# Re-spreading the hosted feed-forward work of a batch's last chunk over the next batch's cross-attention, self-attention and middle phases, with the matching weight-piece ring

A Trainium2 kernel in raw Bass, reviewed for correctness before it was run.

## The reference

~~~python
import numpy as np
import jax
import jax.numpy as jnp
def _softmax(x, axis=-1):
    return jax.nn.softmax(x, axis=axis)
def _gelu(x):
    return jax.nn.gelu(x, approximate=True)
def _silu(x):
    return jax.nn.silu(x)
def _sigmoid(x):
    return jax.nn.sigmoid(x)
def _layernorm(x, axis=-1, eps=1e-05):
    m = jnp.mean(x, axis=axis, keepdims=True)
    v = jnp.var(x, axis=axis, keepdims=True)
    return (x - m) / jnp.sqrt(v + eps)
def _scatter_add(tgt, idx, src, axis=0):
    return tgt.at[idx].add(src)
def _segment_sum(src, seg, n):
    return jax.ops.segment_sum(src, seg, n)
kernel_name = 'mk_xattn_seq_d2_seqx_r2_cbe095'
def setup_inputs(seed: int=0):
    np.random.seed(seed)
    _w = jnp.asarray
    def _rec_inputs():
        import jax
        import jax.numpy as jnp
        _rk = jax.random.key(seed)
        x = -0.0005207 + 1.001 * jax.random.normal(jax.random.fold_in(_rk, 1), (4, 1024, 512), jnp.float32)
        _lenS = 1024 - jax.random.randint(jax.random.fold_in(_rk, 7), (4,), 0, max(1, 1024 // 4) + 1, jnp.int32)
        _lenS2 = 64 - jax.random.randint(jax.random.fold_in(_rk, 8), (4,), 0, max(1, 64 // 4) + 1, jnp.int32)
        _ctx_1024P = jax.random.normal(jax.random.fold_in(_rk, 11), (4, 16, 512), jnp.float32)
        _ctx_1024c = jax.random.dirichlet(jax.random.fold_in(_rk, 511), 0.3 * jnp.ones((16,), jnp.float32), (4, 64))
        _ctx_1024t = jnp.einsum('bsk,bkd->bsd', _ctx_1024c, _ctx_1024P)
        _ctx_1024t = _ctx_1024t * jax.lax.rsqrt(jnp.mean(jnp.square(_ctx_1024t)) + 1e-12) * 0.953939
        ctx_1024 = -0.000514642 + 1.00011 * (_ctx_1024t + 0.3 * jax.random.normal(jax.random.fold_in(_rk, 611), (4, 64, 512), jnp.float32))
        fside_Bx16xSxS2_0 = -1.47943e-05 + 1.00017 * jax.random.normal(jax.random.fold_in(_rk, 12), (4, 16, 1024, 64), jnp.float32)
        return (x, ctx_1024, fside_Bx16xSxS2_0)
    x, ctx_1024, fside_Bx16xSxS2_0 = _rec_inputs()
    def _L0_xattn_setup():
        import jax, jax.numpy as jnp
        import numpy as np
        N_HEADS = 16
        D_MODEL = 512
        D_K = 64
        D_V = 64
        LN_EPS = 1e-06
        key = jax.random.key(seed)
        ks = jax.random.split(key, 16)
        B, L, D = (4, 256, D_MODEL)
        s = 1.0 / np.sqrt(D)
        return {'q': jax.random.normal(ks[0], (B, L, D), jnp.float32), 'k': jax.random.normal(ks[1], (B, L, D), jnp.float32), 'v': jax.random.normal(ks[2], (B, L, D), jnp.float32), 'bias': jax.random.normal(ks[3], (B, N_HEADS, L, L), jnp.float32), 'graph_attn_bias': jax.random.normal(ks[4], (B, N_HEADS, L, L), jnp.float32), 'wq': jax.random.normal(ks[5], (D, N_HEADS * D_K), jnp.float32) * s, 'bq': jnp.zeros((N_HEADS * D_K,), jnp.float32), 'wk': jax.random.normal(ks[6], (D, N_HEADS * D_K), jnp.float32) * s, 'bk': jnp.zeros((N_HEADS * D_K,), jnp.float32), 'wv': jax.random.normal(ks[7], (D, N_HEADS * D_V), jnp.float32) * s, 'bv': jnp.zeros((N_HEADS * D_V,), jnp.float32), 'wo': jax.random.normal(ks[8], (N_HEADS * D_V, D), jnp.float32) * s, 'bo': jnp.zeros((D,), jnp.float32), 'ln_g': jnp.ones((D,), jnp.float32), 'ln_b': jnp.zeros((D,), jnp.float32)}
    _L0_xattn_all = _L0_xattn_setup()
    _L0_xattn_in = {k: v for k, v in _L0_xattn_all.items() if k in ('wq', 'bq', 'wk', 'bk', 'wv', 'bv', 'wo', 'bo', 'ln_g', 'ln_b')}
    del _L0_xattn_all
    def _L1_xattn_setup():
        import jax, jax.numpy as jnp
        import numpy as np
        B, N, M, D, H = (2, 1024, 77, 512, 16)
        DH = D // H
        SCALE = DH ** (-0.5)
        EPS = 1e-05
        def _round_ste(x):
            return x + jax.lax.stop_gradient(jnp.round(x) - x)
        def _fq(x, delta, zp, n_bits):
            xi = _round_ste(x / delta) + zp
            xq = jnp.clip(xi, 0.0, 2.0 ** n_bits - 1.0)
            return (xq - zp) * delta
        def _ln(x, g, b):
            mu = jnp.mean(x, -1, keepdims=True)
            var = jnp.var(x, -1, keepdims=True)
            return (x - mu) * jax.lax.rsqrt(var + EPS) * g + b
        def _attn(x, ctx, wq, wk, wv, wo, bo, dq, dk, dv, dw):
            b, n, _ = x.shape
            m = ctx.shape[1]
            q = (x @ wq).reshape(b, n, H, DH).transpose(0, 2, 1, 3)
            k = (ctx @ wk).reshape(b, m, H, DH).transpose(0, 2, 1, 3)
            v = (ctx @ wv).reshape(b, m, H, DH).transpose(0, 2, 1, 3)
            sim = jnp.einsum('bhid,bhjd->bhij', _fq(q, dq, 128.0, 8), _fq(k, dk, 128.0, 8)) * SCALE
            attn = jax.nn.softmax(sim, axis=-1)
            out = jnp.einsum('bhij,bhjd->bhid', _fq(attn, dw, 0.0, 8), _fq(v, dv, 128.0, 8))
            out = out.transpose(0, 2, 1, 3).reshape(b, n, D)
            return out @ wo + bo
        key = jax.random.key(seed)
        ks = jax.random.split(key, 16)
        w = lambda k, s: jax.random.normal(k, s, jnp.float32) * 0.02
        d = lambda v: jnp.full((1,), v, jnp.float32)
        return {'x': jax.random.normal(ks[0], (B, N, D), jnp.float32), 'context': jax.random.normal(ks[1], (B, M, D), jnp.float32), 'ln1_g': jnp.ones((D,), jnp.float32), 'ln1_b': jnp.zeros((D,), jnp.float32), 'ln2_g': jnp.ones((D,), jnp.float32), 'ln2_b': jnp.zeros((D,), jnp.float32), 'ln3_g': jnp.ones((D,), jnp.float32), 'ln3_b': jnp.zeros((D,), jnp.float32), 'a1_wq': w(ks[2], (D, D)), 'a1_wk': w(ks[3], (D, D)), 'a1_wv': w(ks[4], (D, D)), 'a1_wo': w(ks[5], (D, D)), 'a1_bo': jnp.zeros((D,), jnp.float32), 'a2_wq': w(ks[6], (D, D)), 'a2_wk': w(ks[7], (D, D)), 'a2_wv': w(ks[8], (D, D)), 'a2_wo': w(ks[9], (D, D)), 'a2_bo': jnp.zeros((D,), jnp.float32), 'ff_w1': w(ks[10], (D, 8 * D)), 'ff_b1': jnp.zeros((8 * D,), jnp.float32), 'ff_w2': w(ks[11], (4 * D, D)), 'ff_b2': jnp.zeros((D,), jnp.float32), 'd_q1': d(0.02), 'd_k1': d(0.02), 'd_v1': d(0.02), 'd_w1': d(1.0 / 255.0), 'd_q2': d(0.02), 'd_k2': d(0.02), 'd_v2': d(0.02), 'd_w2': d(1.0 / 255.0)}
    _L1_xattn_all = _L1_xattn_setup()
    _L1_xattn_in = {k: v for k, v in _L1_xattn_all.items() if k in ('ln1_g', 'ln1_b', 'ln2_g', 'ln2_b', 'ln3_g', 'ln3_b', 'a1_wq', 'a1_wk', 'a1_wv', 'a1_wo', 'a1_bo', 'a2_wq', 'a2_wk', 'a2_wv', 'a2_wo', 'a2_bo', 'ff_w1', 'ff_b1', 'ff_w2', 'ff_b2', 'd_q1', 'd_k1', 'd_v1', 'd_w1', 'd_q2', 'd_k2', 'd_v2', 'd_w2')}
    del _L1_xattn_all
    return {'x': x, 'ctx_1024': ctx_1024, 'fside_Bx16xSxS2_0': fside_Bx16xSxS2_0, 'L0_xattn_wq': _L0_xattn_in['wq'], 'L0_xattn_bq': _L0_xattn_in['bq'], 'L0_xattn_wk': _L0_xattn_in['wk'], 'L0_xattn_bk': _L0_xattn_in['bk'], 'L0_xattn_wv': _L0_xattn_in['wv'], 'L0_xattn_bv': _L0_xattn_in['bv'], 'L0_xattn_wo': _L0_xattn_in['wo'], 'L0_xattn_bo': _L0_xattn_in['bo'], 'L0_xattn_ln_g': _L0_xattn_in['ln_g'], 'L0_xattn_ln_b': _L0_xattn_in['ln_b'], 'L1_xattn_ln1_g': _L1_xattn_in['ln1_g'], 'L1_xattn_ln1_b': _L1_xattn_in['ln1_b'], 'L1_xattn_ln2_g': _L1_xattn_in['ln2_g'], 'L1_xattn_ln2_b': _L1_xattn_in['ln2_b'], 'L1_xattn_ln3_g': _L1_xattn_in['ln3_g'], 'L1_xattn_ln3_b': _L1_xattn_in['ln3_b'], 'L1_xattn_a1_wq': _L1_xattn_in['a1_wq'], 'L1_xattn_a1_wk': _L1_xattn_in['a1_wk'], 'L1_xattn_a1_wv': _L1_xattn_in['a1_wv'], 'L1_xattn_a1_wo': _L1_xattn_in['a1_wo'], 'L1_xattn_a1_bo': _L1_xattn_in['a1_bo'], 'L1_xattn_a2_wq': _L1_xattn_in['a2_wq'], 'L1_xattn_a2_wk': _L1_xattn_in['a2_wk'], 'L1_xattn_a2_wv': _L1_xattn_in['a2_wv'], 'L1_xattn_a2_wo': _L1_xattn_in['a2_wo'], 'L1_xattn_a2_bo': _L1_xattn_in['a2_bo'], 'L1_xattn_ff_w1': _L1_xattn_in['ff_w1'], 'L1_xattn_ff_b1': _L1_xattn_in['ff_b1'], 'L1_xattn_ff_w2': _L1_xattn_in['ff_w2'], 'L1_xattn_ff_b2': _L1_xattn_in['ff_b2'], 'L1_xattn_d_q1': _L1_xattn_in['d_q1'], 'L1_xattn_d_k1': _L1_xattn_in['d_k1'], 'L1_xattn_d_v1': _L1_xattn_in['d_v1'], 'L1_xattn_d_w1': _L1_xattn_in['d_w1'], 'L1_xattn_d_q2': _L1_xattn_in['d_q2'], 'L1_xattn_d_k2': _L1_xattn_in['d_k2'], 'L1_xattn_d_v2': _L1_xattn_in['d_v2'], 'L1_xattn_d_w2': _L1_xattn_in['d_w2']}
def reference(x, ctx_1024, fside_Bx16xSxS2_0, L0_xattn_wq, L0_xattn_bq, L0_xattn_wk, L0_xattn_bk, L0_xattn_wv, L0_xattn_bv, L0_xattn_wo, L0_xattn_bo, L0_xattn_ln_g, L0_xattn_ln_b, L1_xattn_ln1_g, L1_xattn_ln1_b, L1_xattn_ln2_g, L1_xattn_ln2_b, L1_xattn_ln3_g, L1_xattn_ln3_b, L1_xattn_a1_wq, L1_xattn_a1_wk, L1_xattn_a1_wv, L1_xattn_a1_wo, L1_xattn_a1_bo, L1_xattn_a2_wq, L1_xattn_a2_wk, L1_xattn_a2_wv, L1_xattn_a2_wo, L1_xattn_a2_bo, L1_xattn_ff_w1, L1_xattn_ff_b1, L1_xattn_ff_w2, L1_xattn_ff_b2, L1_xattn_d_q1, L1_xattn_d_k1, L1_xattn_d_v1, L1_xattn_d_w1, L1_xattn_d_q2, L1_xattn_d_k2, L1_xattn_d_v2, L1_xattn_d_w2):
    import jax
    import jax.numpy as jnp
    def _L0_xattn_ref(q, k, v, bias, graph_attn_bias, wq, bq, wk, bk, wv, bv, wo, bo, ln_g, ln_b):
        import jax, jax.numpy as jnp
        import numpy as np
        N_HEADS = 16
        D_MODEL = 512
        D_K = 64
        D_V = 64
        LN_EPS = 1e-06
        B, Lq, D = q.shape
        H, dk, dv = (N_HEADS, D_K, D_V)
        residual = q
        qh = (q @ wq + bq).reshape(B, Lq, H, dk).transpose(0, 2, 1, 3)
        kh = (k @ wk + bk).reshape(B, k.shape[1], H, dk).transpose(0, 2, 1, 3)
        vh = (v @ wv + bv).reshape(B, v.shape[1], H, dv).transpose(0, 2, 1, 3)
        scores = jnp.einsum('bhqd,bhkd->bhqk', qh / np.sqrt(dk).astype(qh.dtype), kh)
        scores = scores + bias + graph_attn_bias
        weights = jax.nn.softmax(scores, axis=-1)
        ctx = jnp.einsum('bhqk,bhkd->bhqd', weights, vh)
        ctx = ctx.transpose(0, 2, 1, 3).reshape(B, Lq, H * dv)
        out = ctx @ wo + bo + residual
        mu = jnp.mean(out, axis=-1, keepdims=True)
        var = jnp.var(out, axis=-1, keepdims=True)
        out = (out - mu) * jax.lax.rsqrt(var + LN_EPS) * ln_g + ln_b
        return out
    def _L1_xattn_ref(x, context, ln1_g, ln1_b, ln2_g, ln2_b, ln3_g, ln3_b, a1_wq, a1_wk, a1_wv, a1_wo, a1_bo, a2_wq, a2_wk, a2_wv, a2_wo, a2_bo, ff_w1, ff_b1, ff_w2, ff_b2, d_q1, d_k1, d_v1, d_w1, d_q2, d_k2, d_v2, d_w2):
        import jax, jax.numpy as jnp
        import numpy as np
        B, N, M, D, H = (2, 1024, 77, 512, 16)
        DH = D // H
        SCALE = DH ** (-0.5)
        EPS = 1e-05
        def _round_ste(x):
            return x + jax.lax.stop_gradient(jnp.round(x) - x)
        def _fq(x, delta, zp, n_bits):
            xi = _round_ste(x / delta) + zp
            xq = jnp.clip(xi, 0.0, 2.0 ** n_bits - 1.0)
            return (xq - zp) * delta
        def _ln(x, g, b):
            mu = jnp.mean(x, -1, keepdims=True)
            var = jnp.var(x, -1, keepdims=True)
            return (x - mu) * jax.lax.rsqrt(var + EPS) * g + b
        def _attn(x, ctx, wq, wk, wv, wo, bo, dq, dk, dv, dw):
            b, n, _ = x.shape
            m = ctx.shape[1]
            q = (x @ wq).reshape(b, n, H, DH).transpose(0, 2, 1, 3)
            k = (ctx @ wk).reshape(b, m, H, DH).transpose(0, 2, 1, 3)
            v = (ctx @ wv).reshape(b, m, H, DH).transpose(0, 2, 1, 3)
            sim = jnp.einsum('bhid,bhjd->bhij', _fq(q, dq, 128.0, 8), _fq(k, dk, 128.0, 8)) * SCALE
            attn = jax.nn.softmax(sim, axis=-1)
            out = jnp.einsum('bhij,bhjd->bhid', _fq(attn, dw, 0.0, 8), _fq(v, dv, 128.0, 8))
            out = out.transpose(0, 2, 1, 3).reshape(b, n, D)
            return out @ wo + bo
        h1 = _ln(x, ln1_g, ln1_b)
        x = _attn(h1, h1, a1_wq, a1_wk, a1_wv, a1_wo, a1_bo, d_q1, d_k1, d_v1, d_w1) + x
        h2 = _ln(x, ln2_g, ln2_b)
        x = _attn(h2, context, a2_wq, a2_wk, a2_wv, a2_wo, a2_bo, d_q2, d_k2, d_v2, d_w2) + x
        h3 = _ln(x, ln3_g, ln3_b)
        hg = h3 @ ff_w1 + ff_b1
        a, g = jnp.split(hg, 2, axis=-1)
        x = a * jax.nn.gelu(g, approximate=False) @ ff_w2 + ff_b2 + x
        return x
    x = _L0_xattn_ref(x, ctx_1024, ctx_1024, fside_Bx16xSxS2_0, fside_Bx16xSxS2_0, L0_xattn_wq, L0_xattn_bq, L0_xattn_wk, L0_xattn_bk, L0_xattn_wv, L0_xattn_bv, L0_xattn_wo, L0_xattn_bo, L0_xattn_ln_g, L0_xattn_ln_b)
    x = _L1_xattn_ref(x, ctx_1024, L1_xattn_ln1_g, L1_xattn_ln1_b, L1_xattn_ln2_g, L1_xattn_ln2_b, L1_xattn_ln3_g, L1_xattn_ln3_b, L1_xattn_a1_wq, L1_xattn_a1_wk, L1_xattn_a1_wv, L1_xattn_a1_wo, L1_xattn_a1_bo, L1_xattn_a2_wq, L1_xattn_a2_wk, L1_xattn_a2_wv, L1_xattn_a2_wo, L1_xattn_a2_bo, L1_xattn_ff_w1, L1_xattn_ff_b1, L1_xattn_ff_w2, L1_xattn_ff_b2, L1_xattn_d_q1, L1_xattn_d_k1, L1_xattn_d_v1, L1_xattn_d_w1, L1_xattn_d_q2, L1_xattn_d_k2, L1_xattn_d_v2, L1_xattn_d_w2)
    return x
_drawn_inputs = setup_inputs
def setup_inputs(seed=0):
    import zlib
    import numpy as np
    out = dict(_drawn_inputs(seed))
    spreads = {'L0_xattn_bq': (0.0, 0.1),
     'L0_xattn_bk': (0.0, 2.0),
     'L0_xattn_bv': (0.0, 0.1),
     'L0_xattn_bo': (0.0, 0.1),
     'L0_xattn_ln_g': (1.0, 0.2),
     'L0_xattn_ln_b': (0.0, 0.1),
     'L1_xattn_ln1_g': (1.0, 0.6),
     'L1_xattn_ln1_b': (0.0, 0.8),
     'L1_xattn_ln2_g': (1.0, 0.6),
     'L1_xattn_ln2_b': (0.0, 2.0),
     'L1_xattn_ln3_g': (1.0, 0.6),
     'L1_xattn_ln3_b': (0.0, 2.0),
     'L1_xattn_a1_bo': (0.0, 0.476),
     'L1_xattn_a2_bo': (0.0, 0.509),
     'L1_xattn_ff_b1': (0.0, 0.8),
     'L1_xattn_ff_b2': (0.0, 0.476)}
    factors = {'L1_xattn_a1_wq': 8.0,
     'L1_xattn_a1_wk': 8.0,
     'L1_xattn_a1_wv': 8.0,
     'L1_xattn_a1_wo': 8.0,
     'L1_xattn_a2_wq': 17.911,
     'L1_xattn_a2_wk': 6.815}
    for name, (base, spread) in spreads.items():
        noise = np.random.default_rng([zlib.crc32(name.encode()), seed]).standard_normal(out[name].shape)
        drawn = base * np.exp(spread * noise) if base else spread * noise
        out[name] = jnp.asarray(drawn.astype(out[name].dtype))
    for name, factor in factors.items():
        out[name] = (out[name] * factor).astype(out[name].dtype)
    return out
~~~

## The kernel before

This version passed the check below.

Parts that the change does not touch are left out, as marked.

~~~python
from contextlib import ExitStack
import concourse.bass as bass
from concourse import mybir
F32 = mybir.dt.float32
F32R = mybir.dt.float32r
BF16 = mybir.dt.bfloat16
FP16 = mybir.dt.float16
ALU = mybir.AluOpType
ACT = mybir.ActivationFunctionType
AX = mybir.AxisListType.X
P = 128
B, S, D = 4, 1024, 512
SC = 64
H = 16
DK0, DH = 64, 32
CH = 512
NC = S // CH
NT = CH // P
KT = D // P
PAIRS = H // 2
HG = H // 4
FF = 2048
FT = FF // P
KEYT = S // P
UNITS = HG * NT * 4
CHUNKS = B * NC
STEPS0 = 2 * NT
ROUND = 12582912.0
HALF = 1024.0
EPS0, EPS1 = 1e-6, 1e-5
Q_LOW, Q_HIGH = -128.0, 127.0
W_HIGH = 255.0
F_ORDER = ("g0", "a0", "g1", "d0", "a1", "g2", "d1", "a2", "g3", "d2", "a3", "d3")
F_STEPS = [(g[0], int(g[1]), i) for g in F_ORDER for i in range(4)]
F_AT = {step: k for k, step in enumerate(F_STEPS)}
NF = len(F_STEPS)
PIECES = 2 * len(F_ORDER)
F_RING = 3
PIECE_END = [4 * (v // 2) + (3 if F_ORDER[v // 2][0] == "d" else 2 * (v % 2) + 1) for v in range(PIECES)]
LAG_T = 5
A_SLOTS = 18
A_TAIL = 12
S_SLOTS = UNITS + LAG_T + 2
M_SLOTS = 23
class Plan:
    def __init__(self, ends, late=range(0)):
        self.ends = ends
        self.late = late
def host_quarters(in_A, in_S, m_slots):
    ends = []
    for c in range(NC if in_A else 0):
        for s in range(A_SLOTS):
            ends.append(4 * in_A * c + (4 if s < A_TAIL else (12, 19, 26, 32)[min(s - A_TAIL, 3)]))
    first, start = 4 * NC * in_A, len(ends)
    for s in range(S_SLOTS):
        ends.append(min(first + 4 * in_S, first + 4 * in_S * (s + 1) // (S_SLOTS - 1)))
    for s in range(M_SLOTS):
        ends.append(first + 4 * in_S + 4 * sum(1 for m in m_slots if m <= s))
    assert ends[-1] == 4 * NF
    return Plan(ends, range(start, start + S_SLOTS))
FROM_S = host_quarters(0, 28, [s for s in range(M_SLOTS) if s not in (16, 21, 22)])
FROM_A = host_quarters(8, 18, (0, 1, 2, 3, 4, 6, 10, 11, 12, 13, 15, 17, 19, 21))
ALONE = Plan([4 * (k + 1) for k in range(NF)])
def begins_in_A(n):
    return n % NC == NC - 1 and n < CHUNKS - 1
def host_plan(n):
    return FROM_A if begins_in_A(n) else FROM_S
def steps_ending(plan, i):
    if not 0 <= i < len(plan.ends):
        return range(0)
    return range(plan.ends[i - 1] // 4 if i else 0, plan.ends[i] // 4)
LAG_HIGH, LAG_LOW, LAG_KEEP = 2, 3, 4
def steps_due(plan, lag, i):
    def ended(i):
        last = max(j - (lag if j in plan.late else 1) for j in range(i - lag, i + 1))
        last = min(last, len(plan.ends) - 1)
        return plan.ends[last] // 4 if last >= 0 else 0
    return range(ended(i - 1), ended(i))
def pieces_due(plan, lag, i):
    return [v + F_RING for k in steps_due(plan, lag, i) for v in range(PIECES - F_RING) if PIECE_END[v] == k]
def piece_order():
    slot, nth, last, count, latest = {}, {}, {}, [0] * 4, [None] * 4
    for n in range(CHUNKS):
        for v in range(PIECES):
            if begins_in_A(n):
                i = (3, 2)[v % 2] if v < 8 else (v - 8) % 3
            else:
                i = (v + 1) % 3
            count[i] += n > 0
            slot[n, v], nth[n, v], last[n, v] = i, count[i], latest[i]
            latest[i] = (n, v)
    return slot, nth, last, {key: after for after, key in last.items() if key is not None}
MIXED = ("M0", "N0", "M1", "N1")
FIRST = [(0, "q1"), (0, "k1"), (0, "v1")]
def split_on_chip(key):
    return key[1] in MIXED or key in FIRST
def block_order():
    order, slot = [], {}
    for b in range(B):
        first = [(NC * b + c, name) for c in range(NC) for name in ("M0", "N0", "M1", "N1", "q1", "k1", "v1")]
        later = [(NC * b + c, name) for c in range(NC) for name in ("o1", "q2", "o2")]
        for i, key in enumerate(first):
            slot[key] = (1, 0, 2)[i % 3]
        for key in later:
            slot[key] = 1 if key[1] == "q2" else 0
        order += first + later
    landed, count = {}, [0] * 3
    for key in order:
        count[slot[key]] += 16 if split_on_chip(key) else 32
        landed[key] = count[slot[key]]
    return order, slot, landed
BLOCKS, SLOT, LANDED = block_order()
PIECE_SLOT, PIECE_NTH, PIECE_LAST, PIECE_NEXT = piece_order()
KEPT = {"q1": 0, "k1": 1, "v1": 2, "o1": 3, "q2": 4, "o2": 5}
PREP = ["o1", "q2", "o2"]
PREP_IN = {0: ["o1"], 1: ["q2", "o2"]}
def mixed_row(key):
    n, name = key
    return (0 if name[0] == "M" else 8) + B * int(name[1]) + n // NC
def occupant_before(key):
    same = [k for k in BLOCKS[:BLOCKS.index(key)] if SLOT[k] == SLOT[key]]
    return same[-1] if same else None
def bank_fills():
    first = [("ctxT", i) for i in range(2)] + [("k0", q) for q in range(4)]
    first += [("wqT", m) for m in range(PAIRS)] + [("crow", q, h) for q in range(4) for h in range(2)]
    first += [("M", 0, j, q, h) for j in range(KT) for q in range(2) for h in range(2)] + [("v0", q) for q in range(4)]
    first += [("M", 1, j, q, h) for j in range(KT) for q in range(2) for h in range(2)]
    first += [("N", m, g, h) for m in range(PAIRS) for g in range(2) for h in range(2)]
    first += [("k2", i) for i in range(2)] + [("v2", i) for i in range(2)]
    fills = [(*key, n % 8) for n, key in enumerate(first)]
    for b in range(B):
        for n in range(NC * b, NC * b + NC):
            fills += [("xT", n, k, 2 + k) for k in range(KT)]
            for i in range(STEPS0):
                fills += [("s0", n, i, 0), ("p0T", n, i, 1)]
            fills += [("o0", n, t, 2 + t) for t in range(NT)]
            fills += [("h1T", n, k, k) for k in range(KT)]
            fills += [("q1", n, m, (4, 5, 0, 1)[m]) for m in range(HG)]
            fills += [("k1", n, m, 2 + m) for m in range(HG)]
            fills += [("v1", n, t, t) for t in range(NT)]
        for n in range(NC * b, NC * b + NC):
            fills += [("s1", n, u, 2 * ((u + n) % 2)) for u in range(UNITS)]
            fills += [("p1T", n, u, 4) for u in range(UNITS)]
            fills += [("a1", n, hg, 5) for hg in range(HG)]
            fills += [("o1", n, t, t % 2) for t in range(NT)]
            fills += [("h2T", n, k, 2 + k) for k in range(KT)]
            fills += [("q2", n, m, m) for m in range(HG)]
            for t in range(NT):
                fills += [("s2", n, t, (4, 2)[t % 2]), ("p2T", n, t, 0), ("a2", n, t, 1)]
# ... lines 150 to 158 left out
FILL = bank_fills()
ORDER = {key: n for n, key in enumerate(FILL)}
EARLY_CONSTS = ("L0_xattn_bk", "L0_xattn_bq", "L0_xattn_bv")
N_CONST = 6 + 7 + 8
SPLITS = ["k0a", "k0b", "v0a", "v0b", "o0a", "o0b", "k2", "v2"]
RAWS = ["k0a", "k0b", "q0a", "q0b", "v0a", "v0b", "o0a", "o0b", "k2", "v2"]
N_RAW = 3
SPLIT_END = {"k0a": ("k0", 1), "k0b": ("k0", 3), "v0a": ("v0", 1), "v0b": ("v0", 3), "o0a": ("N", 3, 1, 1),
             "o0b": ("N", 7, 1, 1), "k2": ("k2", 1), "v2": ("v2", 1)}
GROUPS = [("M", half, j) for half in range(2) for j in range(KT)] + [("N", m) for m in range(PAIRS)]
GROUP_DMAS = {"M": 1, "N": 4}
STAGED = 4
# ... lines 171 to 176 left out
def build(nc, a, out):
    ctx = ExitStack()
    with ctx:
        def sb(name, shape, dt=F32):
            return ctx.enter_context(nc.sbuf_tensor(name, shape, dt))
        def sem(name):
            return ctx.enter_context(nc.semaphore(name))
        def signal(name, keys, by=1):
            return Signal(sem(name), keys, by)
        def scope(items):
            with ExitStack() as s:
                return [s.enter_context(nc.sbuf_tensor(n, sh, dt)) for n, sh, dt in items]
        def dram(name, shape, dt=F32):
            return nc.dram_tensor(name, shape, dt, kind="Internal").ap()
# ... lines 191 to 241 left out
        fourth = scope([("fw_hi3", [P, 1024], F32R), ("fw_lo3", [P, 1024], F32R)])
        q1.append(sb("q1_odd", [P, HG, CH], BF16))
        k1.append(sb("k1_odd", [P, HG, CH], BF16))
        v1 = sb("v1", [P, KEYT, D], BF16)
        ht_hi = sb("ht_hi", [P, KT, CH], F32R)
# ... lines 247 to 261 left out
        for i in range(F_RING):
            fw_hi.append(sb(f"fw_hi{i}", [P, 1024], F32R))
            fw_lo.append(sb(f"fw_lo{i}", [P, 1024], F32R))
        fw_hi.append(fourth[0])
        fw_lo.append(fourth[1])
        (_, w1_hi, w1_lo) = scope([("pad_w1", [P, 28 * 256], F32), ("w1_hi", [P, 4, 512], F32R), ("w1_lo", [P, 4, 512], F32R)])
        (_, mixed1) = scope([("pad_mixed1", [P, 36 * 256], F32), ("mixed1", [P, 4, 512], F32)])
# ... lines 269 to 275 left out
        NE, NH = 5, 3
# ... lines 277 to 284 left out
        psum = ctx.enter_context(nc.psum_tensor("psum", [P, 8, 512], F32))
# ... lines 286 to 394 left out
        def first_in_S(n):
            return NC * A_SLOTS if begins_in_A(n - 1) else 0
        def first_in_M(n):
            return first_in_S(n) + S_SLOTS
# ... lines 399 to 405 left out
        SOURCE = {"k0a": ("L0_xattn_wk", 0, 0), "k0b": ("L0_xattn_wk", 0, 512), "v0a": ("L0_xattn_wv", 0, 0),
# ... lines 407 to 421 left out
        def _(sp):
# ... lines 423 to 458 left out
            for n, t in cols.items():
                if n not in EARLY_CONSTS:
                    sp.dma_start(t[:], a[n].rearrange("(m p) -> p m", p=P), allow_slow_non_contiguous=True
                                 ).then_inc(consts_loaded, 16)
# ... lines 463 to 487 left out
            sp.wait_ge(small_stored.sem, small_stored.at("v2s"))
            def load_block(key):
                n, name = key
                last = occupant_before(key)
                if last is not None:
                    wait_block_used(sp, last)
                if last in FIRST:
                    sp.wait_ge(block_kept[last], 32)
                if name == "q2":
                    wait_filled(sp, ("a1", n, HG - 1))
                if SLOT[key] == 2 and n >= NC:
                    wait_filled(sp, ("f", NC * (n // NC) - 2, NF - 1))
                if name in PREP:
                    wait_prep_kept(sp, name)
                s = SLOT[key]
                if name in MIXED:
                    sp.dma_start(w_mixed[s][:].rearrange("p k n -> p (k n)"), mixed[mixed_row(key)]).then_inc(w_loaded[s], 16)
                elif key in FIRST:
                    sp.dma_start(w_mixed[s][:], source(name)).then_inc(w_loaded[s], 16)
                else:
                    sp.dma_start(flat(w_hi[s]), kept[KEPT[name], 0]).then_inc(w_loaded[s], 16)
                    sp.dma_start(flat(w_lo[s]), kept[KEPT[name], 1]).then_inc(w_loaded[s], 16)
            def keep_block(key):
                s = SLOT[key]
                sp.wait_ge(block_lo_done.sem, block_lo_done.at((*key, 3)))
                sp.dma_start(kept[KEPT[key[1]], 0], flat(w_hi[s])).then_inc(block_kept[key], 16)
                sp.dma_start(kept[KEPT[key[1]], 1], flat(w_lo[s])).then_inc(block_kept[key], 16)
            def load_piece(n, v):
                r = PIECE_SLOT[n, v]
                if PIECE_LAST[n, v] is not None:
                    before, piece = PIECE_LAST[n, v]
                    wait_filled(sp, ("f", before, PIECE_END[piece]))
                if n == 0:
                    if v >= F_RING:
                        wait_piece_kept(sp, v - F_RING)
                    w, row, col = SOURCE[F_ORDER[v // 2]]
                    if F_ORDER[v // 2][0] == "d":
                        src = a[w][row + 256 * (v % 2):row + 256 * (v % 2) + 256, :]
                    else:
                        src = a[w][:, col + 256 * (v % 2):col + 256 * (v % 2) + 256]
                    n_cols = src.shape[1]
                    sp.dma_start(unsplit[r][:].rearrange("p (k n) -> p k n", n=n_cols),
                                 src.rearrange("(k p) n -> p k n", p=P)).then_inc(raw_piece_loaded[r].sem, 16)
                    return
                if r == F_RING:
                    wait_filled(sp, ("a1", n, HG - 1))
                if n == 1 and v >= PIECES - F_RING:
                    wait_piece_kept(sp, v)
                sp.dma_start(fw_hi[r][:].bitcast(F32), pieces[v, 0]).then_inc(f_loaded[r], 16)
                sp.dma_start(fw_lo[r][:].bitcast(F32), pieces[v, 1]).then_inc(f_loaded[r], 16)
            def keep_piece(v):
                r = PIECE_SLOT[0, v]
                sp.wait_ge(piece_lo_done.sem, piece_lo_done.at(v))
                sp.dma_start(pieces[v, 0], fw_hi[r][:].bitcast(F32)).then_inc(piece_kept[r].sem, 16)
                sp.dma_start(pieces[v, 1], fw_lo[r][:].bitcast(F32)).then_inc(piece_kept[r].sem, 16)
            def feed(n, plan, i):
                if n == 0:
                    for v in pieces_due(plan, LAG_KEEP, i):
                        keep_piece(v)
                for k in steps_ending(plan, i):
                    for v in range(PIECES):
                        after = PIECE_NEXT.get((n, v))
                        if PIECE_END[v] == k and after is not None:
                            if not (begins_in_A(after[0]) and after[1] in (0, 8, 9)):
                                load_piece(*after)
            def load_x(n):
                i = n % 3
                if n >= 3:
                    sp.wait_ge(out_stored[i].sem, out_stored[i].at(n - 3))
                b, c = divmod(n, NC)
                sp.dma_start(x[:, i * NT:i * NT + NT, :],
                             a["x"][b, c * CH:(c + 1) * CH, :].rearrange("(t p) d -> p t d", p=P)).then_inc(x_loaded[i].sem, 16)
            def load_fbias(n, i):
                number = n * STEPS0 + i
                b, c = divmod(n, NC)
                half, t = divmod(i, NT)
                if i >= 3:
                    wait_emptied(sp, ("s0", n, i - 3))
                elif c > 0:
                    wait_emptied(sp, ("s0", n - 1, i - 3 + STEPS0))
                elif n > 0:
                    wait_filled(sp, ("a2", n - 1, NT - 1))
                q = c * CH + t * P
                sp.dma_start(fbias[number % 3][:], a["fside"][b, 8 * half:8 * half + 8, q:q + P, :].rearrange("h p s -> p h s")
                             ).then_inc(fbias_loaded[number % 3], 16)
            def load_batch(b):
                if b > 0:
                    wait_filled(sp, ("a2", NC * b - 1, NT - 1))
                sp.dma_start(crow[:], crows[b]).then_inc(batch_loaded.sem, 16)
                for h in range(4):
                    sp.dma_start(k2[32 * h:32 * h + 32, :, SC * h:SC * h + SC], k2s[32 * h:32 * h + 32, :, b * SC:b * SC + SC]
                                 ).then_inc(batch_loaded.sem, 16)
                for h in range(2):
                    src = v2s[b * SC:b * SC + SC, :].rearrange("s (m h d) -> h s m d", h=2, d=DH)[h]
                    sp.dma_start(v2[64 * h:64 * h + 64, :, DH * h:DH * h + DH], src).then_inc(batch_loaded.sem, 16)
            def load_prep(name):
                p = PREP.index(name)
                if p > 0:
                    sp.wait_ge(prep_lo_done.sem, prep_lo_done.at(PREP[p - 1]))
                sp.dma_start(prep_raw[:], source(name)).then_inc(prep_loaded.sem, 16)
            def keep_prep(name):
                sp.wait_ge(prep_lo_done.sem, prep_lo_done.at(name))
                for part, t in enumerate((prep_hi, prep_lo)):
                    sp.dma_start(kept[KEPT[name], part], flat(t)).then_inc(prep_kept, 16)
            def cross(n):
                b, c = divmod(n, NC)
                if n == 0:
                    load_x(0)
                    load_block((0, "M0"))
                    load_batch(0)
                    for i in range(3):
                        load_fbias(n, i)
                    load_block((0, "N0"))
                    load_block((0, "M1"))
                if c == 0:
                    load_x(n + 1)
                if n < NC:
                    load_prep(PREP_IN[n][0])
                for i in range(3, 7):
                    load_fbias(n, i)
                load_block((n, "N1"))
                load_fbias(n, 7)
                load_block((n, "q1"))
                load_block((n, "k1"))
                load_block((n, "v1"))
                if n == 0:
                    for key in FIRST:
                        keep_block(key)
                if n < NC:
                    keep_prep(PREP_IN[n][0])
                    if n == 1:
                        load_prep(PREP_IN[n][1])
                else:
                    for s in range(A_SLOTS):
                        feed(NC * b - 1, FROM_A, A_SLOTS * c + s)
                if c == 0:
                    for i in range(3):
                        load_fbias(n + 1, i)
                    load_block((n + 1, "M0"))
                    load_block((n + 1, "N0"))
                    load_block((n + 1, "M1"))
                elif n > NC:
                    wait_filled(sp, ("q1", n, 3))
                    for v in (8, 9):
                        load_piece(NC * b - 1, v)
                if n == 1:
                    keep_prep(PREP_IN[n][1])
                if c == NC - 1:
                    wait_block_used(sp, (n, "k1"))
                    sp.wait_ge(rounded.sem, rounded.at(("q1", n, 3)))
                    turn_queries(n - 1)
            def turn_queries(n):
                for h in range(2):
                    sp.dma_start(q1_turned[64 * h:64 * h + 64, :, :], q1[n % NC][64 - 64 * h:128 - 64 * h, :, :]
                                 ).then_inc(q1_turned_loaded.sem, 16)
            def self_attention(n):
                load_block((n, "o1"))
                for s in range(S_SLOTS):
                    if s == 8 and n % NC == NC - 1 and n + 1 < CHUNKS:
                        load_x(n + 1)
                    if n >= 1:
                        feed(n - 1, host_plan(n - 1), first_in_S(n) + s)
                load_block((n, "q2"))
            def middle(n):
                last_of_batch = n % NC == NC - 1
                if n == 0:
                    for v in range(F_RING):
                        load_piece(0, v)
                for s in range(M_SLOTS):
                    if n >= 1:
                        feed(n - 1, host_plan(n - 1), first_in_M(n) + s)
                    if s == 2 and begins_in_A(n):
                        load_piece(n, 0)
                    if n == 0 and s == 8:
                        for v in range(F_RING):
                            keep_piece(v)
                    if s == 4:
                        load_block((n, "o2"))
                    if s == 12 and not last_of_batch:
                        wait_block_used(sp, (n, "q2"))
                        turn_queries(n + 1)
                    if s == 10 and last_of_batch and n + 1 < CHUNKS:
                        load_block((n + 1, "M0"))
                    if s == 18 and last_of_batch and n + 1 < CHUNKS:
                        load_batch(n // NC + 1)
                        for i in range(3):
                            load_fbias(n + 1, i)
                    if s == 19 and last_of_batch and n + 1 < CHUNKS:
                        load_block((n + 1, "N0"))
                if n >= 1:
                    store_out(n - 1)
                if last_of_batch and n + 1 < CHUNKS:
                    load_block((n + 1, "M1"))
            def store_out(n):
                b, c = divmod(n, NC)
                wait_emptied(sp, ("f", n, NF - 2))
                wait_emptied(sp, ("f", n, NF - 1))
                sp.dma_start(out[b, c * CH:(c + 1) * CH, :].rearrange("(t p) d -> p t d", p=P),
                             x[:, n % 3 * NT:n % 3 * NT + NT, :]).then_inc(out_stored[n % 3].sem, 16)
            for b in range(B):
                for n in range(NC * b, NC * b + NC):
                    cross(n)
                for n in range(NC * b, NC * b + NC):
                    self_attention(n)
                    middle(n)
            for k in range(NF):
                feed(CHUNKS - 1, ALONE, k)
# ... lines 695 to 698 left out
        def _(pool):
# ... lines 700 to 739 left out
            def cross(n):
                def host(s):
                    if n >= NC:
                        feed(NC * (n // NC) - 1, FROM_A, A_SLOTS * (n % NC) + s)
                host(0)
                if n == 0:
# ... lines 746 to 750 left out
                for i in range(STEPS0 + 2):
# ... lines 752 to 771 left out
                    host(1 + i)
                host(A_TAIL - 1)
                for t in range(NT):
                    rsqrt(0, n, t)
                    rsqrt(1, n, t)
                    if n == 0:
                        block_low((0, "q1"), range(t, t + 1))
                    host(A_TAIL + t)
                host(A_TAIL + NT)
                host(A_TAIL + NT + 1)
                if n == 0:
                    block_low((0, "k1"), range(4))
# ... lines 784 to 879 left out
        def _(act):
# ... lines 881 to 911 left out
            def round_up(key, buf, inv_delta, before):
                i = bank_of(key)
                wait_filled(act, key)
                if before is not None:
                    act.wait_ge(*before)
                act.activation(buf, bank(i), ACT.Identity, bias=rounder[:], scale=inv_delta).then_inc(emptied[i], 1)
# ... lines 918 to 1008 left out
            def cross(n):
                def host(s):
                    if n >= NC:
                        feed(NC * (n // NC) - 1, FROM_A, A_SLOTS * (n % NC) + s)
                host(0)
                for k in range(KT):
# ... lines 1015 to 1039 left out
                if n < NC:
                    prep_high(PREP_IN[n][0])
                for s in range(A_TAIL - 1, A_TAIL + NT):
                    host(s)
                norm_T("h1T", n, "L1_xattn_ln1_g", "L1_xattn_ln1_b", ht_hi)
                host(A_TAIL + NT)
                host(A_TAIL + NT + 1)
                for i, kind in enumerate(("q1", "k1", "v1")):
                    for m in range(4):
# ... lines 1049 to 1113 left out
        def _(dve):
# ... lines 1115 to 1160 left out
            def take_rounded(key, buf, dst):
                wait_emptied(dve, key)
                link(dve.tensor_scalar(dst, buf, -ROUND, Q_HIGH, ALU.add, ALU.min))
                landed()
                return dve.tensor_scalar(dst, dst, Q_LOW, None, ALU.max)
# ... lines 1166 to 1202 left out
            def quantise_turned(key, dst):
# ... lines 1204 to 1206 left out
                wait_emptied(dve, key)
                link(dve.tensor_scalar(buf[:], buf[:], -ROUND, Q_HIGH, ALU.add, ALU.min))
                landed()
                link(dve.tensor_scalar(dst[0:64], buf[64:128, :], Q_LOW, None, ALU.max))
# ... lines 1211 to 1241 left out
                        emptied_bank(dve.scalar_tensor_tensor(gate[:, m, :], bank(bank_of(key)),
                                                              cols["L1_xattn_ff_b1"][:, 4 * j + m:4 * j + m + 1],
                                                              gate[:, m, :], ALU.add, ALU.mult), key)
                    if kind == "d":
                        if j == 0 and m == 0:
                            dve.wait_ge(bias_added.sem, bias_added.at(("ff_b2", n)))
                        residual(key, xs(n, m))
            def cross(n):
                def host(s):
                    if n >= NC:
                        feed(NC * (n // NC) - 1, FROM_A, A_SLOTS * (n % NC) + s)
                host(0)
                for k in range(KT):
                    key = ("xT", n, k)
                    dve.wait_ge(xhi_done.sem, xhi_done.at((n, k)))
                    emptied_bank(lo_part(ht_lo[:, k, :], bank(bank_of(key)), ht_hi[:, k, :]), key)
                for i in range(STEPS0 + 2):
                    if i < STEPS0:
                        number = n * STEPS0 + i
                        key = ("s0", n, i)
                        e = e0[i % 4][:]
                        dve.wait_ge(fbias_ready.sem, fbias_ready.at((n, i)))
                        wait_filled(dve, key)
                        emptied_bank(dve.scalar_tensor_tensor(e.rearrange("p h s -> p (h s)"),
                                                              fbias[number % 3][:].rearrange("p h s -> p (h s)"), 2.0,
                                                              bank(0), ALU.mult, ALU.add), key)
                        wait_emptied(dve, key)
                        link(dve.tensor_reduce(mx[i % 2][:, 0:8], e, AX, ALU.max))
                        landed()
                        top = mx[i % 2][:, 0:8].rearrange("p (g o) -> p g o", o=1).broadcast_to((P, 8, SC))
                        dve.tensor_tensor(e, e, top, ALU.subtract).then_inc(s0_ready.sem, 1)
                    m = i - 1
                    if 0 <= m < STEPS0:
                        dve.wait_ge(e0_done.sem, e0_done.at((n, m)))
                        if m >= 2:
                            dve.wait_ge(p0_ready.sem, p0_ready.at((n, m - 2)))
                        link(dve.tensor_reduce(rs[m % 2][:, 0:8], e0[m % 4][:], AX, ALU.add))
                        landed()
                        dve.reciprocal(rr[m % 2][:, 0:8], rs[m % 2][:, 0:8]).then_inc(sum0_ready.sem, 1)
                    m = i - 2
                    if m >= 0:
                        dve.wait_ge(phi_done.sem, phi_done.at((n, m)))
                        emptied_bank(lo_part(p0_lo[m % 2][:], bank(1), p0_hi[m % 2][:]), ("p0T", n, m))
                    host(1 + i)
                host(A_TAIL - 1)
                dve.wait_ge(bias_added.sem, bias_added.at(("bo", n)))
                for t in range(NT):
                    host(A_TAIL + t)
                    residual_variance("o0", 0, n, t, EPS0)
                    if t >= 1:
                        normalise(1, n, t - 1)
                    xt = xs(n, t)
                    dve.wait_ge(rstd_ready.sem, rstd_ready.at((0, n, t)))
                    link(dve.scalar_tensor_tensor(xt, xt, mv[:, t, 0:1], rows["L0_xattn_ln_g"][:], ALU.subtract, ALU.mult))
                    landed()
                    link(dve.scalar_tensor_tensor(xt, xt, rstd[:, t:t + 1], rows["L0_xattn_ln_b"][:], ALU.mult, ALU.add))
                    landed()
                    variance(1, n, t, EPS1)
                normalise(1, n, NT - 1)
                low_T("h1T", n, ht_hi, ht_lo)
                host(A_TAIL + NT)
                host(A_TAIL + NT + 1)
                if n % NC == NC - 1 and n > NC:
                    wait_filled(dve, ("f", NC * (n // NC) - 1, PIECE_END[6]))
                for m in range(HG):
                    quantise(("q1", n, m), q1[n % NC][:, m, :])
                for m in range(HG):
                    if n % NC == 0:
                        quantise(("k1", n, m), k1[n % NC][:, m, :])
                    else:
                        quantise_turned(("k1", n, m), k1[n % NC][:, m, :])
                for t in range(NT):
                    quantise(("v1", n, t), v1[:, n % NC * NT + t, :])
            def weighted_low(n, hg):
                key = ("a1", n, hg)
                dve.wait_ge(hi_done.sem, hi_done.at(key))
                emptied_bank(lo_part(ht_lo[:, hg, :], bank(bank_of(key)), ht_hi[:, hg, :]), key)
            def self_attention(n):
                for s in range(S_SLOTS):
                    if s < UNITS:
                        wait_filled(dve, ("s1", n, s))
                        i = bank_of(("s1", n, s))
                        dve.tensor_reduce(mx1[:, s % 4:s % 4 + 1], psum[:, i:i + 2, :].rearrange("p i n -> p (i n)"),
                                          AX, ALU.max).then_inc(maxed1.sem, 1)
                    u = s - LAG_T
                    if 0 <= u < UNITS:
                        key = ("p1T", n, u)
                        wait_filled(dve, key)
                        if u % 4 == 0 and u >= 8:
                            g = u // 4 - 2
                            if g % 4 == 3:
                                wait_filled(dve, ("a1", n, g // 4))
                            else:
                                dve.wait_ge(w1T_used.sem, w1T_used.at((n, g)))
                        emptied_bank(dve.tensor_scalar(w1T[u % 8][:].rearrange("p k q -> p (k q)"),
                                                       bank(bank_of(key)).bitcast(FP16), -HALF, W_HIGH, ALU.add, ALU.min), key)
                    hg, at = divmod(s - LAG_T - 19, 16)
                    if hg >= 0 and at == 0:
                        weighted_low(n, hg)
                    if n >= 1:
                        feed(n - 1, host_plan(n - 1), first_in_S(n) + s)
                weighted_low(n, HG - 1)
            def middle(n):
                def host(s):
                    if n >= 1:
                        feed(n - 1, host_plan(n - 1), first_in_M(n) + s)
                dve.wait_ge(bias_added.sem, bias_added.at(("a1_bo", n)))
                for s in range(NT + 2):
                    host(s)
                    if s < NT:
                        residual_variance("o1", 2, n, s, EPS1)
                    if 1 <= s <= NT:
                        normalise(2, n, s - 1)
                for m in range(HG):
                    host(NT + 2 + m)
                    if m == 0:
                        low_T("h2T", n, ht_hi, ht_lo)
                    quantise(("q2", n, m), q2T[:, m, :])
                for s in range(2 * NT + 1):
                    host(2 * NT + 2 + s)
                    if s < NT:
                        key = ("s2", n, s)
                        i = bank_of(key)
                        wait_filled(dve, key)
                        sc = psum[:, i:i + 2, :].rearrange("p i (h s) -> p (i h) s", s=SC)
                        link(dve.tensor_reduce(mx[s % 2][:], sc, AX, ALU.max))
                        landed()
# ... lines 1369 to 1379 left out
                    if 0 <= t < NT:
                        key = ("p2T", n, t)
                        wait_filled(dve, key)
                        emptied_bank(dve.tensor_scalar(w2T[t % 2][:].rearrange("p k q -> p (k q)"),
                                                       bank(bank_of(key)).bitcast(FP16), -HALF, W_HIGH, ALU.add, ALU.min), key)
                    t = s - 4
                    if 0 <= t < NT:
# ... lines 1387 to 1411 left out
        def _(pe):
# ... lines 1413 to 1565 left out
            def feed(n, plan, i):
                for quarter in range(plan.ends[i - 1] if i else 0, plan.ends[i]):
                    step_k, k = divmod(quarter, KT)
                    kind, j, m = F_STEPS[step_k]
# ... lines 1570 to 1601 left out
            def cross(n):
                def host(s):
                    if n >= NC:
                        feed(NC * (n // NC) - 1, FROM_A, A_SLOTS * (n % NC) + s)
                pe.wait_ge(x_loaded[n % 3].sem, x_loaded[n % 3].at(n))
                for k in range(KT):
# ... lines 1608 to 1644 left out
                for t in range(NT):
                    host(A_TAIL + t)
                    norm_T("h1T", 1, n, t)
                for i, kind in enumerate(("q1", "k1")):
# ... lines 1649 to 1781 left out
NAMES = ["x", "ctx_1024", "fside_Bx16xSxS2_0", "L0_xattn_wq", "L0_xattn_bq", "L0_xattn_wk", "L0_xattn_bk", "L0_xattn_wv",
# ... lines 1783 to 1788 left out
SHORT = {"ctx_1024": "ctx", "fside_Bx16xSxS2_0": "fside"}
def kernel(**inputs):
# ... lines 1791 to 1795 left out
    for name in NAMES:
        v = np.ascontiguousarray(inputs[name])
        arrays[f"in_{name}"] = v
        aps[SHORT.get(name, name)] = nc.dram_tensor(f"in_{name}", v.shape, mybir.dt.from_np(v.dtype), kind="ExternalInput").ap()
    out = nc.dram_tensor("out", (B, S, D), F32, kind="ExternalOutput").ap()
# ... lines 1801 to 1803 left out
~~~

## The change

The feed-forward of the last chunk of a batch is hosted inside the next batch's phases. The change moves more of it into cross-attention: ten steps per cross instead of eight, some of them placed at slots 0, 4 and 8, the last two inside the score loop, so that the tensor engine has work there. Self-attention then carries 16 steps and the middle phase 12. The ring assignment of weight pieces, the pieces loaded by hand and the guard on the fourth ring slot now follow `IN_A`.

~~~diff
--- before.py
+++ after.py
@@ -49,18 +49,19 @@
 def host_quarters(in_A, in_S, m_slots):
     ends = []
     for c in range(NC if in_A else 0):
         for s in range(A_SLOTS):
-            ends.append(4 * in_A * c + (4 if s < A_TAIL else (12, 19, 26, 32)[min(s - A_TAIL, 3)]))
+            ends.append(4 * in_A * c + (4 * (1 + s // 4) if s < A_TAIL else (19, 26, 33, 40)[min(s - A_TAIL, 3)]))
     first, start = 4 * NC * in_A, len(ends)
     for s in range(S_SLOTS):
         ends.append(min(first + 4 * in_S, first + 4 * in_S * (s + 1) // (S_SLOTS - 1)))
     for s in range(M_SLOTS):
         ends.append(first + 4 * in_S + 4 * sum(1 for m in m_slots if m <= s))
     assert ends[-1] == 4 * NF
     return Plan(ends, range(start, start + S_SLOTS))
 FROM_S = host_quarters(0, 28, [s for s in range(M_SLOTS) if s not in (16, 21, 22)])
-FROM_A = host_quarters(8, 18, (0, 1, 2, 3, 4, 6, 10, 11, 12, 13, 15, 17, 19, 21))
+IN_A = 10
+FROM_A = host_quarters(IN_A, 16, (0, 1, 2, 3, 4, 6, 11, 12, 13, 15, 17, 20))
 ALONE = Plan([4 * (k + 1) for k in range(NF)])
 def begins_in_A(n):
     return n % NC == NC - 1 and n < CHUNKS - 1
 def host_plan(n):
@@ -82,9 +83,9 @@
     slot, nth, last, count, latest = {}, {}, {}, [0] * 4, [None] * 4
     for n in range(CHUNKS):
         for v in range(PIECES):
             if begins_in_A(n):
-                i = (3, 2)[v % 2] if v < 8 else (v - 8) % 3
+                i = (3, 2)[v % 2] if v < IN_A else (v - IN_A) % 3
             else:
                 i = (v + 1) % 3
             count[i] += n > 0
             slot[n, v], nth[n, v], last[n, v] = i, count[i], latest[i]
@@ -547,9 +548,9 @@
                 for k in steps_ending(plan, i):
                     for v in range(PIECES):
                         after = PIECE_NEXT.get((n, v))
                         if PIECE_END[v] == k and after is not None:
-                            if not (begins_in_A(after[0]) and after[1] in (0, 8, 9)):
+                            if not (begins_in_A(after[0]) and after[1] in (0, IN_A, IN_A + 1)):
                                 load_piece(*after)
             def load_x(n):
                 i = n % 3
                 if n >= 3:
@@ -627,9 +628,9 @@
                     load_block((n + 1, "N0"))
                     load_block((n + 1, "M1"))
                 elif n > NC:
                     wait_filled(sp, ("q1", n, 3))
-                    for v in (8, 9):
+                    for v in (IN_A, IN_A + 1):
                         load_piece(NC * b - 1, v)
                 if n == 1:
                     keep_prep(PREP_IN[n][1])
                 if c == NC - 1:
@@ -1301,9 +1302,9 @@
                 low_T("h1T", n, ht_hi, ht_lo)
                 host(A_TAIL + NT)
                 host(A_TAIL + NT + 1)
                 if n % NC == NC - 1 and n > NC:
-                    wait_filled(dve, ("f", NC * (n // NC) - 1, PIECE_END[6]))
+                    wait_filled(dve, ("f", NC * (n // NC) - 1, PIECE_END[IN_A - 2]))
                 for m in range(HG):
                     quantise(("q1", n, m), q1[n % NC][:, m, :])
                 for m in range(HG):
                     if n % NC == 0:
~~~

## The check

The check is the build for the chip, then a run in the instruction-level simulator with its race detector on. The run must end, and the outputs must be finite and agree with the reference within bounds. The ways it can end:

A. it passes
B. a data race: two accesses to the same memory (SBUF, PSUM or DRAM) that nothing orders, a PSUM bank conflict among them
C. a semaphore race: a wait that different increments can meet, or an increment or clear that is not ordered with a wait and can change what the wait sees
D. deadlock or hang: instructions wait on each other for ever, whether the build finds the cycle, the simulator stops, or the run times out
E. NaN or inf turns up in an output or on the way
F. wrong values: finite, but they differ from the reference by more than the check allows
G. a read of memory that was never written or still holds another tile's data, or an access out of bounds
H. the build refuses the kernel: no space, an operand or instruction that the hardware rules do not allow, or a check of the builder such as low-precision accumulation
I. the chip stops the program with an error

## The review, before the run

**Step totals.** Two crosses of 10, plus 16, plus 12 entries in `m_slots`, make 48 = `NF`, so `assert ends[-1] == 4 * NF` holds. Ends within a cross are 4, 8 and 12 at slots 0, 4 and 8, then 19, 26, 33 and 40.

**Ring slots.** The A part covers steps 0 to 19, which is exactly pieces 0 to 9. Even pieces sit in ring slot 3 and odd ones in slot 2. Pieces 10 and 11 get slots 0 and 1, are skipped in SP's `feed`, and are loaded after `wait_filled(sp, ("q1", n, 3))`. They are first needed at step 20, in self-attention. Safe.

**Fourth slot against `q1_odd`/`k1_odd`.** By their sizes, `fw_hi3` and `fw_lo3` appear to share bytes with these two. The last piece in slot 3 is now 8, with `PIECE_END[8]` = 17. DVE waits for that step before the first `quantise` of q1. PE runs step 17 in tail slot 14 of the second cross, before q1. Safe.

**Bank turnover in the tail.** In slot 13 PE starts step 6, which presumably needs step 4's bank emptied; DVE does that at its slot 14. DVE gets there without the h1T transposes. Step 8 starts in slot 14 and needs step 6, emptied at slot 15, before `low_T`. Slot 15 needs nothing that is emptied only in slot 16. Safe.

**First cross of a batch (c = 0).** Slots 0, 4 and 8 run steps 0 to 2 with pieces 0 and 1. Piece 0 is loaded in `middle` at `s == 2`; piece 1 is loaded when the even chunk's step 47 ends. Both are issued before the cross. Safe.

**Second cross (c = 1): when SP issues the piece loads.** This place deserves the least trust.
- Slot 0 runs step 10, slot 4 step 11 and slot 8 step 12. Step 12 is the first step of `d0`.
- A `d` step contracts over both of its pieces, 6 and 7 (`row + 256 * (v % 2)`). All four quarters of step 12 fall in slot 8, so both pieces must have landed there.
- Piece 6 follows piece 4 in slot 3. Piece 4 ends at step 9, so SP loads piece 6 during the c = 0 feed. Good.
- Piece 7 follows piece 5 in slot 2. `PIECE_END[5]` = 11, and step 11 now ends in slot 4 of c = 1. SP's c = 1 feed must therefore load it.
- SP does not interleave that feed with the cross. It issues `load_block((n, "N1"))`, q1, k1 and `load_block((n, "v1"))` first, and only then runs `for s in range(A_SLOTS): feed(...)`.
- For c = 1, v1 has index 13 in `first`, so its block slot is 0. The occupant before it is N1, index 10, also slot 0. SP sits in `wait_block_used(sp, last)` until PE has finished with N1.
- N1 serves the second half of `STEPS0`. Its last product needs `p0_lo` of m = 7, which DVE writes in loop trip i = 9, the trip of slot 10. PE reaches slot 8 at about i = 7.

PE at slot 8 therefore waits for piece 7, SP waits for N1 to be released before it issues piece 7, and PE releases N1 only after slot 8. This is a closed cycle, first met at n = 3 while hosting chunk 1. The old plan ran only step 8 (piece 4) before slot 12 of c = 1. `d0` began at slot 13, after N1, so SP's late feed was early enough.

PE's host calls and piece wait are in omitted lines. They could break the cycle only if PE's slot 8 came after its last N1 product. DVE hosts slot 8 at i = 7 (`host(1 + i)`), so that is unlikely. If PE skipped slots 4 and 8, steps would be missing and the readers would wait as well.

**Numerics.** Step order and arithmetic are unchanged, so no value should move.

A 6%, B 3%, C 1%, D 87%, E 0.5%, F 1%, G 1%, H 0.5%, I 0%.

Forecast: D

## The result

The version deadlocked.

~~~text
DeadlockException: Deadlock detected!
simulate(): machine quiescent with 30 timeline(s) still parked — deadlock:
  core 0 I-12541: parked on SemWait { wait: SyncWait { sync_type: semaphore, id: 181, ant_name: Some("phi_done"), wait_mode: sem_ge_imm, wait_value: Some(31), wait_reg: None }, receive_overhead_ns: 7 }
  core 0 I-12543: parked on DeviceAcquire { device: Engine { engine: DVE, component: WAIT_STAGE }, role: OTHER, parts: DeviceParts { mask: 65535, mode: 0 } }
  core 0 I-23654: parked on DeviceAcquire { device: Engine { engine: PE, component: WAIT_STAGE }, role: OTHER, parts: DeviceParts { mask: 65535, mode: 0 } }
  core 0 I-23654: parked on SemWait { wait: SyncWait { sync_type: semaphore, id: 166, ant_name: Some("f_loaded2"), wait_mode: sem_ge_imm, wait_value: Some(128), wait_reg: None }, receive_overhead_ns: 29 }
  core 0 I-23655: parked on DeviceAcquire { device: Engine { engine: PE, component: WAIT_STAGE }, role: OTHER, parts: DeviceParts { mask: 65535, mode: 0 } }
  core 0 I-23656: parked on DeviceAcquire { device: Engine { engine: PE, component: WAIT_STAGE }, role: OTHER, parts: DeviceParts { mask: 65535, mode: 0 } }
  core 0 I-23657: parked on DeviceAcquire { device: Engine { engine: PE, component: WAIT_STAGE }, role: OTHER, parts: DeviceParts { mask: 65535, mode: 0 } }
  core 0 I-23658: parked on DeviceAcquire { device: Engine { engine: PE, component: WAIT_STAGE }, role: OTHER, parts: DeviceParts { mask: 65535, mode: 0 } }
  core 0 I-23659: parked on DeviceAcquire { device: Engine { engine: PE, component: WAIT_STAGE }, role: OTHER, parts: DeviceParts { mask: 65535, mode: 0 } }
  core 0 I-23661: parked on DeviceAcquire { device: Engine { engine: PE, component: WAIT_STAGE }, role: OTHER, parts: DeviceParts { mask: 65535, mode: 0 } }
  core 0 I-2623: parked on SemWait { wait: SyncWait { sync_type: semaphore, id: 182, ant_name: Some("var_ready"), wait_mode: sem_ge_imm, wait_value: Some(41), wait_reg: None }, receive_overhead_ns: 35 }
  core 0 I-2625: parked on DeviceAcquire { device: Engine { engine: Pool, component: WAIT_STAGE }, role: OTHER, parts: DeviceParts { mask: 65535, mode: 0 } }
  core 0 I-2627: parked on DeviceAcquire { device: Engine { engine: Pool, component: WAIT_STAGE }, role: OTHER, parts: DeviceParts { mask: 65535, mode: 0 } }
  core 0 I-2629: parked on DeviceAcquire { device: Engine { engine: Pool, component: WAIT_STAGE }, role: OTHER, parts: DeviceParts { mask: 65535, mode: 0 } }
  core 0 I-2631: parked on DeviceAcquire { device: Engine { engine: Pool, component: WAIT_STAGE }, role: OTHER, parts: DeviceParts { mask: 65535, mode: 0 } }
[cut]
~~~

## Why

**What the log counts out.** PE is parked on `f_loaded2` at 128. `load_piece` adds 16 for each of two DMAs, so a piece is worth 32 and 128 is the fourth piece in ring slot 2. Counting starts at chunk 1 (`count[i] += n > 0`). There `(3, 2)[v % 2] if v < IN_A` gives slot 2 pieces 1, 3, 5, 7 and 9. The fourth is piece 7 of chunk 1.

DVE waits for `phi_done` at 31. With one increment per key and eight keys a chunk, 3 × 8 + 7 = 31 is key (3, 6), which DVE reads in trip i = 8 of `cross(3)`. Chunk 3 is the second cross of batch 1 and hosts chunk 1.

**What PE needs.** In that cross the ends start at 40. `4 * (1 + s // 4) if s < A_TAIL` makes them 44, 48 and 52, so slots 0, 4 and 8 run steps 10, 11 and 12. Step 12 opens `d0`, whose weights are pieces 6 and 7. Piece 7 reuses piece 5's slot, and `PIECE_END[5]` is 11. SP therefore issues piece 7 in its `feed` for slot 4 of this cross.

**Code order.** On SP, `load_block((n, "v1"))` stands before `feed(NC * b - 1, FROM_A, A_SLOTS * c + s)`. Block v1 of chunk 3 has index 13 and slot 0; the occupant before it is N1, index 10. SP must pass `wait_block_used(sp, last)` for N1 first.

On PE, step 12 in slot 8 stands before the last N1 products. Those need `p0_lo` for m = 6 and 7, and DVE is still waiting to make the one for m = 6.

**The cycle.** PE waits for piece 7, which SP has not issued. SP cannot pass v1 until N1 is free. N1 is freed by later PE work. Had SP passed v1, its next piece wait would have been for step 11, which PE runs before step 12, so piece 7 would have been issued. ACT and Pool would starve behind this; Pool's `var_ready` wait is on variances that DVE has not reached.

**Why the old plan ran.** Its second cross began at step 8 and ran only that step before slot 12. Quarter 50, the third of step 12, fell in slot 13, after the score loop. Both halves of the change matter: ten steps per cross make the second cross start at step 10, and slots 0, 4 and 8 then reach step 12. Starting at step 8, the same spread would reach only step 10, whose piece 5 is loaded during the first cross.

The edits to the ring rule (piece 7 follows piece 5 in slot 2 under the old rule too), to the skip list, to the hand-loaded pieces and to DVE's guard, now on `PIECE_END[IN_A - 2]`, play no part in the cycle.

**Smallest repair (not run).** No repair is shown. In SP's `cross`, for `n >= NC`, run `feed` for slots 0 to 4 before `load_block((n, "v1"))`, and slots 5 to 17 where the loop stands now. SP then waits for step 11, which PE runs in slot 4, and issues piece 7 before it waits for N1. In the first cross the moved part loads piece 2 after step 1, also run by slot 4. This cures the order; it silences nothing.

**Not settled.** SP's own parked line is not among those printed before the cut, and the bodies of `wait_block_used` and PE's loop are left out. SP might have stopped earlier, at k1 on M1. DVE's place in trip 8 lies after its wait on `e0_done` for (3, 7), so the last score was already made and this is unlikely. Placing the moved feed ahead of k1 would remove that dependence too. Whether the repaired version meets the remaining checks is not shown.

## On a chip

Yes, it would hang: SP issues its DMAs in program order, and the wait for N1 depends on work that PE has queued behind its own wait for piece 7. This rests on the kernel's code and on the Trainium skill's "Debugging Trainium Hangs", which lists an unsatisfiable set of semaphore waits as a usual cause of a kernel hang; no chip run is shown.

## The review in hindsight

The review forecast D and named the cycle that the log shows. The deciding step was to read SP's program order instead of only the shared plan: "SP does not interleave that feed with the cross." From there it matched v1 with N1 by index in `first`, found that `PIECE_END[5]` = 11 falls in slot 4 of the second cross, and compared this with the old plan.

The log agrees with it in detail: 128 on `f_loaded2` is piece 7 of chunk 1, and 31 on `phi_done` is key (3, 6), read one trip after the trip in which it placed slot 8.

One step was left open. It put SP at v1 without working out whether k1, which waits for M1, could hold SP earlier. Both places come before the feed that issues piece 7, and SP passing k1 only brings it to v1, so the forecast did not depend on it.

## What to carry to other kernels

When work is moved earlier inside a shared schedule, check each engine's own program order, not only the shared plan. The engine that issues the loads may run its part of the plan in one batch after other blocking waits. For each moved step, find the load it needs, the place where that load is issued, and every wait that stands before it on that queue. If one of those waits is released only by work queued behind the moved step, the two can never both proceed.
